# A change to a kernel

A Trainium2 kernel in Tile. Each change is traced through the code before it is run; then its result is given, and at the end why.

## The inputs

From the reference program:

~~~python
kernel_name = 'mk_gnn_ffn_d2_gnn_r8_7b97f5'
~~~

The reference program's inputs, by name, type and shape:

~~~text
x: float32 [1250, 512]
src: int32 [41250]
dst: int32 [41250]
edge_type_32: int32 [41250]
edge_weight1: float32 [41250, 1]
L0_gnn_bases: float32 [8, 512, 512]
L0_gnn_w_comp: float32 [32, 8]
L0_gnn_h_bias: float32 [512]
L0_ffn_w_gating: float32 [512, 16]
L0_ffn_w1: float32 [16, 512, 256]
L0_ffn_w2: float32 [16, 256, 512]
L1_gnn_wc: float32 [512, 512]
L1_gnn_wn: float32 [512, 512]
L1_gnn_bias: float32 [512]
L1_ffn_expert_weights: float32 [512, 2]
L1_ffn_expert_indices: int32 [512, 2]
L1_ffn_w1: float32 [8, 512, 256]
L1_ffn_w2: float32 [8, 256, 512]
~~~

## The kernel

This version passes the check below. Parts that the changes do not touch are left out, as marked.

~~~python
from contextlib import ExitStack
import concourse.bass as bass
import concourse.tile as tile
from concourse import mybir
from concourse.masks import make_identity
from concourse._compat import with_exitstack
F32 = mybir.dt.float32
F16 = mybir.dt.float16
BF16 = mybir.dt.bfloat16
I32 = mybir.dt.int32
U16 = mybir.dt.uint16
AF = mybir.ActivationFunctionType
ALU = mybir.AluOpType
AX = mybir.AxisListType
# ... lines 15 to 24 stand in the diff
KEEP = 3
EPS_LN = 1e-5
EPS_GATE = 1e-9
# ... lines 28 to 30 left out
def kernel_body(
    ctx: ExitStack,
    tc: tile.TileContext,
    x_in: bass.AP,
    src: bass.AP,
# ... lines 36 to 48 left out
    f1_indices: bass.AP,
    f1_w1: bass.AP,
    f1_w2: bass.AP,
    out: bass.AP,
):
    nc = tc.nc
    N, D = x_in.shape
    E = src.shape[0]
    R, NBASE = w_comp.shape
    NB = -(-N // P)
    KD = D // 128
# ... lines 60 to 65 stand in the diff
    CAP = float(max(min(N, int(N * 2 * 2.0 / NX)), 4))
    assert NCH * EP == E and KD * 128 == D and D <= 512 and NW * WN == NB * P
    assert T1 <= 512 and H0 == 256 and H1 == 256 and R == 32 and NBASE * WN == 128 and NW % 16 == 0
    assert CAP <= STRIDE and N <= 2048
    blocks = split(N, P)
# ... lines 71 to 73 left out
    assert T1 == NTB * P and H0 == H1 and SLOTS1 + 128 * NL <= N
    NH = STRIDE - SLOTS
    const = ctx.enter_context(tc.tile_pool(name="const", bufs=1))
    small = ctx.enter_context(tc.tile_pool(name="small", bufs=2))
    dram = ctx.enter_context(tc.tile_pool(name="dram", bufs=1, space=bass.MemoryType.DRAM))
    psum = ctx.enter_context(tc.tile_pool(name="psum", bufs=1, space=bass.MemoryType.PSUM))
    def mm_tile(name):
        return psum.tile([128, 512], F32, tag="mm", name=name, bufs=6)
    def tr_tile(name, dtype=F32):
        return psum.tile([128, 512 if dtype == F32 else 1024], dtype, tag="tr", name=name, bufs=2)
    def behind(ins, other, done=True):
        tc.add_manual_dep(ins.ins, other.ins.name, mybir.DependencyInfo(
# ... lines 86 to 92 stand in the diff
    tys = dram.tile([NW, WE], BF16, name="tys")
    xd = dram.tile([T1, D], F32, name="xd")
    yd = dram.tile([NX1 * SLOTS1, D], F32, name="yd")
    yl = dram.tile([NX1 * NL * 128, D], F32, name="yl")
    late1 = dram.tile([NX1, NL * 128], I32, name="late1")
    nsplit = split(N, -(-N // 3))
    def row_of(row, n):
        return bass.AP(tensor=row.tensor, offset=row.offset, ap=[[0, P], [1, n]])
    x = const.tile([P, NB, D], F32, name="x")
    ident = const.tile([P, P], F32, name="ident")
    ones_c = const.tile([P, 1], F32, name="ones_c")
    eps = const.tile([P, 1], F32, name="eps")
    ones = const.tile([P, P], F16, name="ones")
# ... lines 106 to 112 stand in the diff
    iota16 = pairs[:, 0, 0, :]
    kind = const.tile([P, 1], F32, name="kind")
    ids_far = const.tile([P, NX], F32, name="ids_far")
# ... lines 116 to 123 stand in the diff
    gat = const.tile([P, NB, 2], F32, name="gat")
    where = const.tile([P, NB, 2], I32, name="where")
    tok = const.tile([P, 3, NX], I32, name="tok")
    wpool = ctx.enter_context(tc.tile_pool(name="weights", bufs=NBASE))
# ... lines 128 to 134 stand in the diff
    def ln_scale(mv, nb, name, table=True):
        y = small.tile([P, NB], F32, tag="lny", name=f"y_{name}")[:, :nb]
        t = small.tile([P, NB], F32, tag="lnt", name=f"t_{name}")[:, :nb]
# ... lines 138 to 140 left out
        else:
            u = small.tile([P, NB], F32, tag="lnu", name=f"u_{name}")
            h = small.tile([P, NB], I32, tag="lnh", name=f"h_{name}")[:, :nb]
            nc.vector.tensor_scalar(u[:, :nb], mv[:, :nb, 1], EPS_LN, None, op0=ALU.add)
            nc.vector.tensor_scalar(h, u.bitcast(I32)[:, :nb], 1, None, op0=ALU.arith_shift_right)
# ... lines 146 to 163 left out
    def ln_stats(mv, i, b, name):
        st = small.tile([P, 6], F32, tag="st", name=f"st_{name}_{b}", bufs=3)
        nc.vector.bn_stats(st, x[:, b, :])
        nc.vector.bn_aggr(mv[:, i, :], st)
    def layernorm(pool, name, b):
        mv = small.tile([P, 1, 2], F32, tag="mv1", name=f"mv_{name}_{b}")
        ln_stats(mv, 0, b, name)
        y = ln_scale(mv, 1, f"{name}_{b}", name != "b")
        xn = pool.tile([P, D], F32, tag="xn", name=f"xn_{name}_{b}")
        nc.vector.tensor_scalar(xn, x[:, b, :], mv[:, 0, 0:1], y[:, 0:1], op0=ALU.subtract, op1=ALU.mult)
        return xn
    with tc.tile_pool(name="edges", bufs=1) as ep:
        dst_i = ep.tile([EP, NCH], I32, name="dst_i")
        src_i = ep.tile([EP, NCH], I32, name="src_i")
        typ_i = ep.tile([EP, NCH], I32, name="typ_i")
# ... lines 179 to 185 stand in the diff
        hand = tc.manual_schedule(engines={
            mybir.EngineType.DVE, mybir.EngineType.Activation, mybir.EngineType.Pool, mybir.EngineType.SP})
        hand.__enter__()
        first = nc.sync.dma_start(dst_i, cols)
# ... lines 190 to 203 left out
            if b0 < 6:
                behind(load, edges if b0 else first)
        nc.scalar.dma_start(comp, bass.AP(tensor=w_comp.tensor, offset=w_comp.offset,
# ... lines 207 to 214 stand in the diff
        kind_i = ep.tile([P, 1], I32, name="kind_i")
        for j in range(4):
            nc.gpsimd.iota(kind_i[j * R:(j + 1) * R], pattern=[[0, 1]], base=0, channel_multiplier=1)
        make_identity(nc, ident)
        own = ep.tile([128, 4], F32, name="own")
        nc.gpsimd.memset(own, 1.0)
        nc.gpsimd.affine_select(out=own, in_=own, compare_op=ALU.is_ge, fill=0.0, base=0,
                                pattern=[[-R, 4]], channel_multiplier=1)
# ... lines 223 to 231 stand in the diff
        nc.vector.memset(tail[:, :, 1], -1.0)
        nc.scalar.dma_start(pay[E:, :].rearrange("(p c) f -> p (c f)", p=128), tail.rearrange("p c f -> p (c f)"))
        nc.vector.memset(pairs, -8192.0)
        nc.vector.tensor_copy(wrow, wrow_i)
        nc.vector.tensor_copy(wcol, wcol_i)
        nc.vector.tensor_copy(pairs[:, 0, 0, :], iota_i[:, :WN])
        nc.vector.tensor_copy(pairs[:, 1, 1, :], iota_i[:, :WN])
        nc.vector.tensor_copy(iota, iota_i)
        nc.vector.tensor_scalar(ids_far, iota_i[:, :NX], -float(NX), None, op0=ALU.add)
        nc.vector.tensor_copy(number, number_i)
# ... lines 242 to 258 stand in the diff
        packed = nc.scalar.dma_start(
            pay[:E, :].rearrange("(p c) f -> p (c f)", p=EP), pk.rearrange("p c f -> p (c f)"))
        for load in loads[2:]:
# ... lines 262 to 264 left out
        nc.gpsimd.affine_select(out=before, in_=before, compare_op=ALU.is_gt, fill=0.0, base=0,
                                pattern=[[1, P]], channel_multiplier=-1)
        part = [ep.tile([128, NBASE], F32, name=f"part{i}") for i in range(2)]
        left = comp
        for i in range(3):
            cut = ep.tile([128, NBASE], BF16, name=f"cut{i}")
            nc.vector.tensor_copy(cut, left)
            nc.vector.tensor_tensor(diag[:, i], cut.unsqueeze(1).to_broadcast([128, 4, NBASE]),
                                    own.unsqueeze(2).to_broadcast([128, 4, NBASE]), ALU.mult)
# ... lines 274 to 290 stand in the diff
            y = ln_scale(mv[:, b0:b0 + nb], nb, f"a_{b0}")
# ... lines 292 to 304 stand in the diff
                nc.sync.dma_start(xa[b0 * P:, :], xn[:nl, 0, :])
        pts = {}
# ... lines 307 to 350 stand in the diff
        place = rp.tile([EP, 1], F32, name="place")
# ... lines 352 to 373 stand in the diff
        return e4, keep
    def rare_sums(rp, n):
        big = weights("big")
        rows1, ms = big[:EP, :D], big[:EP, D:2 * D]
        rowst = big[:, 2 * D:2 * D + KD * EP].rearrange("p (k e) -> p k e", k=KD)
# ... lines 379 to 385 stand in the diff
            nc.tensor.transpose(ptt[:R, :EP], typ, ident[:EP, :EP])
            tyt = rp.tile([R, EP], F32, name="tyt")
            nc.vector.tensor_copy(tyt, ptt[:R, :EP])
            comp1 = rp.tile([R, NBASE], F32, name="comp1")
            nc.sync.dma_start(comp1, w_comp)
            pcf = tr_tile("pcf")
            nc.tensor.matmul(pcf[:EP, :NBASE], tyt, comp1, start=True, stop=True)
            cf = rp.tile([EP, NBASE], F32, name="cf")
            nc.vector.tensor_scalar(cf, pcf[:EP, :NBASE], e4[:, 3:4], keep, op0=ALU.mult, op1=ALU.mult)
            from_i = rp.tile([EP, 1], I32, name="from_i")
            nc.vector.tensor_copy(from_i, e4[:, 0:1])
            nc.gpsimd.indirect_dma_start(
                out=rows1, out_offset=None, in_=xa[:, :],
                in_offset=bass.IndirectOffsetOnAxis(ap=from_i[:, 0:1], axis=0))
            prt = tr_tile("prt")
            for k in range(KD):
                nc.tensor.transpose(prt[:, k * EP:(k + 1) * EP], rows1[:, k * 128:(k + 1) * 128], ident[:EP, :EP])
            nc.vector.tensor_copy(rowst.rearrange("p k e -> p (k e)"), prt[:, :KD * EP])
            for i in range(NBASE):
                gb = weights(f"gb_{i}").rearrange("p (k o) -> p k o", k=KD)
                nc.sync.dma_start(gb, bases[i].rearrange("(k p) o -> p k o", p=128))
                pm = mm_tile(f"pm_{i}")
                for k in range(KD):
                    nc.tensor.matmul(pm[:EP, :D], rowst[:, k, :], gb[:, k, :], start=(k == 0), stop=(k == KD - 1))
                if i == 0:
                    nc.vector.tensor_scalar(ms, pm[:EP, :D], cf[:, i:i + 1], None, op0=ALU.mult)
                else:
                    nc.vector.scalar_tensor_tensor(ms, pm[:EP, :D], cf[:, i:i + 1], ms, op0=ALU.mult, op1=ALU.add)
            for b, (n0, nn) in enumerate(blocks):
                px = mm_tile(f"px_{b}")
                nc.vector.tensor_scalar(hd1[:, :nn], iota[:EP, n0:n0 + nn], e4[:, 1:2], None, op0=ALU.is_equal)
# ... lines 417 to 425 stand in the diff
            nc.vector.tensor_scalar(hd2, iota[:EP], e4[:, 1:2], None, op0=ALU.is_equal)
            for b, (n0, nn) in enumerate(blocks):
                cs = rp.tile([P, N], U16, name="cs")
                nc.sync.dma_start(cs, cnt[n0:n0 + P, :])
                for s, (s0, sn) in enumerate(nsplit):
                    pq = mm_tile(f"pq_{b}_{s}")
                    nc.tensor.matmul(pq[:nn, :sn], hd2[:, n0:n0 + nn], hs1[:, s0:s0 + sn], start=True, stop=True)
                    nc.vector.tensor_tensor(cs[:nn, s0:s0 + sn], pq[:nn, :sn], cs[:nn, s0:s0 + sn], ALU.add)
                nc.sync.dma_start(cnt[n0:n0 + P, :], cs)
    def expert_weights(name, w1, w2, after=None):
        t = weights(f"w_{name}")
        h = w1.shape[1]
        t1 = t[:, :KD * h].rearrange("p (k h) -> p k h", k=KD)
        t2 = t[:, KD * h:].rearrange("p (j d) -> p j d", j=h // 128)
        for load in (nc.sync.dma_start(t1, w1.rearrange("(k p) h -> p k h", p=128)),
                     nc.sync.dma_start(t2, w2.rearrange("(k p) d -> p k d", p=128))):
# ... lines 442 to 448 stand in the diff
        aggts = {b: None for b in range(NB)}
        aggts[0] = aggp.tile([128, KD, NBASE, P], F32, tag="aggt", name="aggt_0")
        rt = l0.enter_context(tc.tile_pool(name="route", bufs=1))
        rb = l0.enter_context(tc.tile_pool(name="routeb", bufs=1))
        kp = l0.enter_context(tc.tile_pool(name="blk", bufs=2))
        masks = rt.tile([P, NB, 2, NX], F16, name="masks")
        msum = rt.tile([P, NB + 1, 2 * NX], F16, name="msum")
        at = rt.tile([P, NB, 2], F32, name="at")
# ... lines 457 to 459 left out
        l0.enter_context(tc.manual_schedule(engines={mybir.EngineType.PE}))
        coefs, hotss, hotps, pouts, counts, otts, xns, xts = {}, {}, {}, {}, {}, {}, {}, {}
# ... lines 462 to 465 left out
        def route_turn(b):
            pt = tr_tile(f"pb_{b}")
# ... lines 468 to 471 left out
        def route_gates(b):
# ... lines 473 to 480 left out
            gates, rest, hit = row("gates"), row("rest"), row("hit")
# ... lines 482 to 500 left out
        def route_places(b):
            mine = masks[:, b].rearrange("p j e -> p (j e)")
            pin = tr_tile(f"pin_{b}")
# ... lines 504 to 507 left out
            nc.vector.tensor_reduce(at[:, b, :], pos, AX.X, ALU.add)
        def field(t, b):
            return t[:, :, 8 * b:8 * b + 8].rearrange("p c w -> p w c")
        def types(b):
# ... lines 512 to 519 stand in the diff
                for i in range(3):
                    nc.tensor.matmul(pc[:, g * 32:(g + 1) * 32], otts[b][:, g * 128:(g + 1) * 128],
                                     diag[:, i].rearrange("p j b -> p (j b)"), start=(i == 0), stop=(i == 2))
            coefs[b] = coef = kp.tile([P, 8, WC, NBASE], F32, tag="coef", name=f"coef_{b}")
            for o in range(2):
                nc.vector.tensor_tensor(
                    coef[:, o::2],
                    pc[:, o * WC * 32:(o + 1) * WC * 32].rearrange("p (c j b) -> p j c b", c=WC, j=4),
                    field(slot_n, b)[:, o::2].unsqueeze(3).to_broadcast([P, 4, WC, NBASE]), ALU.mult)
            hotss[b] = hot = kp.tile([P, 8, WC, WN], F16, tag="hot", name=f"hot_{b}")
            nc.vector.tensor_tensor(
# ... lines 531 to 542 stand in the diff
            if m0 == 0:
                pouts[b] = mm_tile(f"pout_{b}")
            for m in range(m0, m1):
                i, k = divmod(m, KD)
                nc.tensor.matmul(pouts[b][:nn, :D], aggts[b][:, k, i, :nn], bs[i][:, k, :],
                                 start=(m == 0), stop=(m == NBASE * KD - 1))
# ... lines 549 to 571 stand in the diff
                        hotss[b][:, w, cs, TN * q:TN * q + TN].unsqueeze(2).to_broadcast([P, n, NBASE, TN]), ALU.mult)
                return msgs, wt
            def gather_sum(b, w):
                msgs, wt = gather(b, w) if (b, w) not in ahead else ahead[(b, w)]
# ... lines 576 to 583 stand in the diff
                pt = tr_tile(f"pg_{b}_{w}")
                for k in range(KD):
                    nc.tensor.transpose(pt[:, k * 128:(k + 1) * 128], ag[:, k * 128:(k + 1) * 128], ident)
                for k in range(KD):
                    nc.scalar.copy(
                        aggts[b][:, k, :, w * WN:(w + 1) * WN].rearrange("p b (q t) -> p b q t", q=4),
                        pt[:, k * 128:(k + 1) * 128].rearrange("p (q b t) -> p b q t", q=4, b=NBASE))
# ... lines 591 to 629 stand in the diff
                for w in range(nw):
# ... lines 631 to 640 stand in the diff
                        store_counts(b, wp.tile([P, N], U16, tag="cs", name=f"cs_{b}", bufs=1))
                    if last is not None:
# ... lines 643 to 662 left out
        kept_hots = l0.enter_context(tc.tile_pool(name="kept_hots", bufs=4 * KEEP))
# ... lines 664 to 666 left out
        def seats(j, b0, b1):
# ... lines 668 to 676 left out
            for b in range(b0, b1):
                nc.vector.tensor_scalar(spot[:, b, j, :], iota[:, :STRIDE], at[:, b, j:j + 1], None, op0=ALU.is_equal)
        LB = NB - 1
        route_rows(LB - 1)
        product(LB, 0, 8)
        route_turn(LB - 1)
        product(LB, 8, 16)
        route_gates(LB - 1)
        product(LB, 16, 26)
        route_places(LB - 1)
# ... lines 687 to 696 stand in the diff
        nc.tensor.matmul(pall[:, :NX], ones, msum[:, NB, :NX], start=True, stop=True)
        kept = spots.tile([P, NX], F32, name="kept")
        nc.vector.tensor_scalar(kept, pall[:, :NX], CAP, None, op0=ALU.min)
        firsts = spots.tile([P, NB, NX], F32, name="firsts")
        nc.vector.tensor_tensor(firsts, masks[:, :, 1, :], kept.unsqueeze(1).to_broadcast([P, NB, NX]), ALU.mult)
        ahead = spots.tile([P, NB], F32, name="ahead")
        nc.vector.tensor_reduce(ahead, firsts, AX.X, ALU.add)
        nc.vector.tensor_tensor(at[:, :, 1], at[:, :, 1], ahead, ALU.add)
        seats(0, LB, NB)
# ... lines 706 to 715 left out
        nc.vector.tensor_scalar(idx, idx, float(NX), float(STRIDE), op0=ALU.add, op1=ALU.mult)
# ... lines 717 to 719 left out
        nc.vector.scalar_tensor_tensor(spill, at, float(SLOTS), fits, op0=ALU.is_ge, op1=ALU.mult)
# ... lines 721 to 726 left out
        room = aggp.tile([128, KD, NBASE, P], F32, tag="aggt", name="room")
        store_counts(LB, room.rearrange("p k b t -> p (k b t)").bitcast(U16)[:, :N], named)
    def fetch(pool, name, rows, index, n):
        pieces = split(n, 128)
        xg = pool.tile([128, len(pieces), D], F32, tag="xg", name=f"xg_{name}")
        for c, (c0, cn) in enumerate(pieces):
            nc.gpsimd.indirect_dma_start(
                out=xg[:cn, c, :], out_offset=None, in_=rows[:, :],
                in_offset=bass.IndirectOffsetOnAxis(ap=index(c, cn), axis=0))
        return xg
    def turned_rows(pool, name, xg, n):
        xgt = pool.tile([128, KD, n], F32, tag="xgt", name=f"xgt_{name}")
        for c, (c0, cn) in enumerate(split(n, 128)):
            pt = tr_tile(f"pt_{name}_{c}")
# ... lines 741 to 767 left out
    def some_weights(t, w1, w2, e):
        t1 = t[:, :KD * H0].rearrange("p (k h) -> p k h", k=KD)
# ... lines 770 to 789 left out
    with tc.tile_pool(name="slots", bufs=3) as gp:
        def rows_of(e):
            return fetch(gp, f"f0_{e}", xb, lambda c, cn: tok[:cn, c, e:e + 1], SLOTS)
        def choices():
# ... lines 794 to 828 left out
            for g in range(G1):
                seat = gp.tile([P, SLOTS1], F16, tag="seat", name=f"seat_{g}")
                nc.vector.tensor_scalar(seat, iota[:, :SLOTS1], at1[:, g:g + 1], None, op0=ALU.is_equal)
                for c, (c0, cn) in enumerate(split(SLOTS1, 128)):
                    nc.tensor.matmul(ptok[c][:cn, :NX1], seat[:, c0:c0 + cn], mine1[:, g, :],
                                     start=(g == 0), stop=(g == G1 - 1))
            for c, (c0, cn) in enumerate(split(SLOTS1, 128)):
                nc.vector.tensor_copy(tok1[:cn, c, :], ptok[c][:cn, :NX1])
            nc.vector.tensor_reduce(is1[:, 0:1], over, AX.X, ALU.add)
            pm = tr_tile("pm1")
            nc.tensor.matmul(pm[:1, 0:1], is1[:, 0:1], ones_c, start=True, stop=True)
            nc.vector.tensor_scalar(more1, pm[:1, 0:1], 0.0, None, op0=ALU.is_gt)
        with tc.manual_schedule(engines={mybir.EngineType.Pool}):
# ... lines 842 to 848 stand in the diff
                nc.sync.dma_start(late.rearrange("e s -> s e"), tok[:NH, SLOTS // 128, :])
                with tc.tile_pool(name="over", bufs=1) as vp:
                    with tc.For_i(0, n_more, 1) as e:
                        lt = vp.tile([NH, 1], I32, name="lt")
                        nc.sync.dma_start(lt, late[bass.ds(e, 1), :].rearrange("o s -> s o"))
                        t1, t2 = some_weights(vp.tile([128, KD * D], F32, name="wv"), f0_w1, f0_w2, e)
                        slots(vp, "more", fetch(vp, "more", xb, lambda c, cn: lt[:cn, 0:1], NH), NH, t1, t2,
                              lambda c0, cn: yg.rearrange("(e s) d -> e s d", e=NX)[
                                  bass.ds(e, 1), SLOTS + c0:SLOTS + c0 + cn, :].rearrange("o s d -> (o s) d"), AF.Relu)
        top = gp.tile([P, NB], F32, name="top", bufs=1)
        acc = gp.tile([P, N], F32, name="acc", bufs=1)
        for e in range(NX):
            t1, t2 = expert_weights(f"f0_{e}", f0_w1[e], f0_w2[e])
# ... lines 862 to 883 left out
        most = gp.tile([P, 1], F32, name="most", bufs=1)
        nc.vector.tensor_reduce(most, top, AX.X, ALU.max)
        nc.vector.tensor_scalar(most, most, 255.5, None, op0=ALU.is_gt)
# ... lines 887 to 891 left out
    with tc.tile_pool(name="sage", bufs=1) as sp, tc.tile_pool(name="rows", bufs=2) as fp, \
            tc.tile_pool(name="join", bufs=4) as jp:
# ... lines 894 to 897 left out
        def combine(b):
            for j in range(2):
                yr = jp.tile([P, D], F32, tag="yr", name=f"yr_{b}_{j}")
                nc.gpsimd.indirect_dma_start(
                    out=yr, out_offset=None, in_=yg[:, :],
                    in_offset=bass.IndirectOffsetOnAxis(ap=where[:, b, j:j + 1], axis=0))
# ... lines 904 to 914 left out
        def finish(b):
            n0, nn = blocks[b]
            pa = mm_tile(f"pal_{b}")
# ... lines 918 to 927 left out
        for b, (n0, nn) in enumerate(blocks):
# ... lines 929 to 932 left out
            pt = tr_tile(f"pt_c_{b}")
# ... lines 934 to 954 left out
    with tc.If(n_big > 0):
        with tc.tile_pool(name="high", bufs=1) as hp:
# ... lines 957 to 977 left out
    for b in range(NTB):
        held = mean(b)
# ... lines 980 to 992 left out
    def join(rows, index, weight):
        for b in range(NTB):
            for g in range(TOPK * b, TOPK * b + TOPK):
                yr = zp.tile([P, D], F32, tag="yr1", name=f"yr1_{g}")
                nc.gpsimd.indirect_dma_start(
                    out=yr, out_offset=None, in_=rows[:, :],
                    in_offset=bass.IndirectOffsetOnAxis(ap=index[:, g:g + 1], axis=0))
                nc.vector.scalar_tensor_tensor(x[:, b, :], yr, weight[:, g:g + 1], x[:, b, :], op0=ALU.mult, op1=ALU.add)
    n_more1 = nc.values_load(more1[0:1, 0:1], min_val=0, max_val=1)
    with tc.If(n_more1 > 0):
        with tc.tile_pool(name="over1", bufs=1) as vp:
# ... lines 1004 to 1013 left out
            with tc.For_i(0, NX1, 1) as e:
                lt = vp.tile([128, NL], I32, name="lt1")
                nc.sync.dma_start(lt, late1[bass.ds(e, 1), :].rearrange("o (c p) -> p (o c)", p=128))
                t1, t2 = some_weights(weights("wl"), f1_w1, f1_w2, e)
# ... lines 1018 to 1021 left out
            place = vp.tile([P, G1], F32, name="place")
# ... lines 1023 to 1035 left out
_OUTS = [((1250, 512), 'float32')]
def kernel(**inputs):
# ... lines 1038 to 1048 left out
    for i, (shape, dtype) in enumerate(_OUTS):
# ... lines 1050 to 1054 left out
    got = tuple(r.results[0][f"out_{i}_dram"] for i in range(len(_OUTS)))
    return got[0]
~~~

## The check

Each version is built for the chip and then run in the instruction-level simulator with its race detector on. The run must end, and the outputs must be finite and agree with the reference within bounds. A version can fail by a data race, a semaphore race, a deadlock, NaN or inf, wrong values, a read of memory that it has not written, or a refusal by the build. The simulator fills memory that was never written with NaN and refuses most reads of bytes that still belong to an earlier tile. Tile gives a tile its slot at its first write; tiles of one tag take their slots in the order in which the code first writes them, while other ready work may be reordered; a deadlock over slots is found when the kernel is built.

## Change 1, to the kernel above

~~~diff
--- before.py
+++ after.py
@@ -15,10 +15,11 @@
 P = 128
 EP = 125
 WN = 16
-WC = 5
+WC = 6
+CUT = (0, 80, 208, 336)
 TN = 4
-QLO = (0, 0, 1, 2)
-QHI = (1, 2, 3, 4)
+QLO = (0, 1, 3, 4)
+CC = 5
 SLOTS = 256
 STRIDE = 320
 SLOTS1 = 192
@@ -60,6 +61,8 @@
     NCH = E // EP
     NW = 8 * NB
     WE = WC * 128
+    HE = CUT[-1]
+    CE = CC * 128
     NX, _, H0 = f0_w1.shape
     NX1, _, H1 = f1_w1.shape
     T1, TOPK = f1_indices.shape
@@ -86,7 +89,7 @@
             mybir.DependencyClass.Sync if done else mybir.DependencyClass.NoSync, mybir.DependencyReason.DATA), reason="later")
     xa = dram.tile([N, D], F32, name="xa")
     xb = dram.tile([N, D], F32, name="xb")
-    pay = dram.tile([E + WE, 4], F32, name="pay")
+    pay = dram.tile([E + CE, 4], F32, name="pay")
     cnt = dram.tile([NB * P, N], U16, name="cnt")
     yg = dram.tile([NX * STRIDE, D], F32, name="yg")
     late = dram.tile([NX, NH], I32, name="late")
@@ -106,7 +109,7 @@
     before = const.tile([P, P], F16, name="before")
     iota = const.tile([P, N], F16, name="iota")
     wrow = const.tile([P, NW], F32, name="wrow")
-    wcol = const.tile([P, 1], F32, name="wcol")
+    wcol = const.tile([P, 2], F32, name="wcol")
     qlo = const.tile([P, WC], F32, name="qlo")
     qhi = const.tile([P, WC], F32, name="qhi")
     pairs = const.tile([P, 2, 2, WN], F32, name="pairs")
@@ -116,8 +119,9 @@
     number = const.tile([P, NB], F32, name="number")
     real = const.tile([P, NB], F32, name="real")
     wg = const.tile([128, KD, NX], F32, name="wg")
-    start_f = const.tile([NW, 1], F32, name="start_f")
+    start_f = const.tile([NW, 2], F32, name="start_f")
     trips = const.tile([1, 1], I32, name="trips")
+    trips_c = const.tile([1, 1], I32, name="trips_c")
     more = const.tile([1, 1], I32, name="more")
     rare = const.tile([1, 1], I32, name="rare")
     trips_f = const.tile([1, 1], F32, name="trips_f")
@@ -128,7 +132,8 @@
     l0 = ExitStack()
     hold = l0.enter_context(tc.tile_pool(name="hold", bufs=1))
     slot_i = hold.tile([P, WC, NW], I32, name="slot_i")
-    slot_s = hold.tile([P, WC, NW], F32, name="slot_s")
+    cnt_s = hold.tile([P, CC, NW], F32, name="cnt_s")
+    cnt_d = hold.tile([P, CC, NW], F32, name="cnt_d")
     slot_d = hold.tile([P, WC, NW], F32, name="slot_d")
     slot_n = hold.tile([P, WC, NW], F32, name="slot_n")
     diag = hold.tile([128, 3, 4, NBASE], BF16, name="diag")
@@ -179,7 +184,7 @@
         norm = ep.tile([EP, NCH], F32, name="norm")
         comp = ep.tile([128, NBASE], F32, name="comp")
         pk = weights("pk")[:EP, :NCH * 4].rearrange("p (c f) -> p c f", f=4)
-        tail = ep.tile([128, WC, 4], F32, name="tail")
+        tail = ep.tile([128, CC, 4], F32, name="tail")
         mv = ep.tile([P, NB, 2], F32, name="mv")
         iota_i = weights("iota_i").bitcast(I32)[:, :N]
         cols = dst.rearrange("(p c) -> p c", p=EP)
@@ -207,8 +212,8 @@
                                           ap=[[0, 4], [NBASE, R], [1, NBASE]]))
         wrow_i = ep.tile([P, NW], I32, name="wrow_i")
         nc.gpsimd.iota(wrow_i, pattern=[[WN, NW]], base=0, channel_multiplier=0)
-        wcol_i = ep.tile([P, 1], I32, name="wcol_i")
-        nc.gpsimd.iota(wcol_i, pattern=[[0, 1]], base=0, channel_multiplier=WN)
+        wcol_i = ep.tile([P, 2], I32, name="wcol_i")
+        nc.gpsimd.iota(wcol_i, pattern=[[WN // 2, 2]], base=0, channel_multiplier=WN)
         nc.gpsimd.iota(iota_i, pattern=[[1, N]], base=0, channel_multiplier=0)
         number_i = ep.tile([P, NB], I32, name="number_i")
         nc.gpsimd.iota(number_i, pattern=[[P, NB]], base=0, channel_multiplier=1)
@@ -223,9 +228,12 @@
         nc.gpsimd.affine_select(out=own, in_=own, compare_op=ALU.is_ge, fill=0.0, base=R - 1,
                                 pattern=[[R, 4]], channel_multiplier=-1)
         for c in range(WC):
-            held = [q for q in range(4) if QLO[q] <= c <= QHI[q]]
+            held = [q for q in range(4) if QLO[q] <= c <= QLO[q] + 1]
             nc.gpsimd.memset(qlo[:, c:c + 1], float(TN * min(held)))
             nc.gpsimd.memset(qhi[:, c:c + 1], float(TN + TN * max(held)))
+            if c % 3 == 0:
+                nc.gpsimd.affine_select(out=qlo[:, c:c + 1], in_=qlo[:, c:c + 1], compare_op=ALU.is_gt, fill=8192.0,
+                                        base=CUT[1], pattern=[[0, 1]], channel_multiplier=-1)
         nc.vector.memset(ones_c, 1.0)
         nc.vector.memset(eps, EPS_LN)
         nc.vector.memset(tail, 0.0)
@@ -242,17 +250,21 @@
         nc.vector.tensor_scalar(real, number_i, float(N), None, op0=ALU.is_lt)
         nc.vector.tensor_copy(kind, kind_i)
         nc.vector.tensor_copy(pk[:, :, 1], dst_i)
-        below = ep.tile([EP, NW], F32, name="below")
-        nc.vector.tensor_scalar(below, wrow[:EP], pk[:, 0, 1:2], None, op0=ALU.is_gt)
+        below = ep.tile([EP, 2, NW], F32, name="below")
         pr = tr_tile("pr")
-        nc.tensor.matmul(pr[:NW, 0:1], below, ones_c[:EP], start=True, stop=True)
-        row_f = ep.tile([NW, 1], F32, name="row_f")
-        row_i = ep.tile([NW, 1], I32, name="row_i")
-        nc.vector.tensor_scalar(row_f, pr[:NW, 0:1], -1.0, 0.0, op0=ALU.add, op1=ALU.max)
+        for h in range(2):
+            nc.vector.tensor_scalar(below[:, h, :], wrow[:EP], pk[:, 0, 1:2], -float(WN // 2 * h),
+                                    op0=ALU.subtract, op1=ALU.is_gt)
+            nc.tensor.matmul(pr[:NW, h:h + 1], below[:, h, :], ones_c[:EP], start=True, stop=True)
+        row_f = ep.tile([NW, 2], F32, name="row_f")
+        row_i = ep.tile([NW, 2], I32, name="row_i")
+        nc.vector.tensor_scalar(row_f, pr[:NW, 0:2], -1.0, 0.0, op0=ALU.add, op1=ALU.max)
         nc.vector.tensor_copy(row_i, row_f)
-        rows = ep.tile([NW, NCH], I32, name="rows")
-        nc.gpsimd.indirect_dma_start(
-            out=rows, out_offset=None, in_=cols, in_offset=bass.IndirectOffsetOnAxis(ap=row_i[:, 0:1], axis=0))
+        rows = ep.tile([NW, 2, NCH], I32, name="rows")
+        for h in range(2):
+            nc.gpsimd.indirect_dma_start(
+                out=rows[:, h, :], out_offset=None, in_=cols,
+                in_offset=bass.IndirectOffsetOnAxis(ap=row_i[:, h:h + 1], axis=0))
         nc.vector.tensor_copy(pk[:, :, 0], src_i)
         nc.vector.tensor_copy(pk[:, :, 2], typ_i)
         nc.vector.tensor_copy(pk[:, :, 3], norm)
@@ -274,17 +286,21 @@
             if i < 2:
                 nc.vector.tensor_tensor(part[i], left, cut, ALU.subtract)
                 left = part[i]
-        lower = ep.tile([NW, NCH], F32, name="lower")
-        nc.vector.tensor_scalar(lower, rows, wcol[:NW], None, op0=ALU.is_lt)
+        lower = ep.tile([NW, 2, NCH], F32, name="lower")
+        for h in range(2):
+            nc.vector.tensor_scalar(lower[:, h, :], rows[:, h, :], wcol[:NW, h:h + 1], None, op0=ALU.is_lt)
         nc.vector.tensor_reduce(start_f, lower, AX.X, ALU.add)
         nc.vector.scalar_tensor_tensor(start_f, row_f, float(NCH), start_f, op0=ALU.mult, op1=ALU.add)
-        start_i = ep.tile([NW, 1], I32, name="start_i")
-        nc.vector.tensor_copy(start_i, start_f)
-        pw = ep.tile([NW, WE, 4], F32, name="pw")
-        nc.gpsimd.indirect_dma_start(
-            out=pw.rearrange("w e f -> w (e f)"), out_offset=None, in_=pay[:, :],
-            in_offset=bass.IndirectOffsetOnAxis(ap=start_i[:, 0:1], axis=0))
-        pwt = ep.tile([NW, WE], BF16, name="pwt")
+        start_i = ep.tile([NW, 3], I32, name="start_i")
+        nc.vector.tensor_copy(start_i[:, :2], start_f)
+        nc.vector.tensor_scalar(start_i[:, 2:], start_f[:, 0:1], float(HE), None, op0=ALU.add)
+        pw = ep.tile([NW, CE, 4], F32, name="pw")
+        pw1 = ep.tile([NW, HE, 4], F32, name="pw1")
+        for h, t in enumerate((pw[:, :HE, :], pw1, pw[:, HE:, :])):
+            nc.gpsimd.indirect_dma_start(
+                out=t.rearrange("w e f -> w (e f)"), out_offset=None, in_=pay[:, :],
+                in_offset=bass.IndirectOffsetOnAxis(ap=start_i[:, h:h + 1], axis=0))
+        pwt = ep.tile([NW, WC, 128], BF16, name="pwt")
         for b0, nb in groups:
             for b in range(b0, b0 + nb):
                 ln_stats(mv, b, b, "a")
@@ -292,13 +308,15 @@
             shift = small.tile([P, NB], F32, tag="shift", name=f"shift_{b0}")
             nc.vector.scalar_tensor_tensor(shift[:, :nb], mv[:, b0:b0 + nb, 0], -1.0, y, op0=ALU.mult, op1=ALU.mult)
             if b0 == 6:
-                nc.vector.tensor_copy(pwt, pw[:, :, 2])
+                for h, t in enumerate((pw, pw1)):
+                    nc.vector.tensor_copy(pwt[:, 3 * h, :], t[:, :128, 2])
+                    nc.vector.tensor_copy(pwt[:, 3 * h + 1:3 * h + 3, :].rearrange("w c e -> w (c e)"), t[:, CUT[1]:HE, 2])
             xn = weights(f"xn_a_{b0}")[:, :nb * D].rearrange("p (b d) -> p b d", b=nb)
             for b in range(b0, b0 + nb):
                 i = b - b0
                 nc.scalar.activation(xn[:, i, :], x[:, b, :], AF.Identity, bias=shift[:, i:i + 1], scale=y[:, i:i + 1])
             if b0 == 6:
-                nc.sync.dma_start(tys, pwt)
+                nc.sync.dma_start(tys, pwt.rearrange("w c e -> w (c e)"))
             if nb == 3:
                 nc.sync.dma_start(xa[b0 * P:(b0 + nb) * P, :].rearrange("(b p) d -> p b d", p=P), xn)
             else:
@@ -307,44 +325,40 @@
         for f in (0, 1, 3):
             pts[f] = pt = (tr_tile if f else mm_tile)(f"ps_{f}")
             for c in range(WC):
-                nc.tensor.transpose(pt[:, c * NW:(c + 1) * NW], pw[:, c * 128:(c + 1) * 128, f], ident[:NW, :NW])
+                e0 = CUT[c % 3]
+                nc.tensor.transpose(pt[:, c * NW:(c + 1) * NW], (pw1 if c > 2 else pw)[:, e0:e0 + 128, f], ident[:NW, :NW])
         got = {f: pt[:, :WC * NW].rearrange("p (c w) -> p c w", c=WC) for f, pt in pts.items()}
         nc.scalar.copy(slot_i, got[0])
         nc.vector.tensor_tensor(slot_d, got[1], wrow.unsqueeze(1).to_broadcast([P, WC, NW]), ALU.subtract)
-        nc.scalar.copy(slot_s, got[0])
         nc.vector.tensor_copy(slot_n, got[3])
-        every = [P, WC, NW]
-        hit = ep.tile(every, F32, name="hit")
-        upper = ep.tile(every, F32, name="upper")
-        nc.vector.tensor_tensor(hit, slot_d, qlo.unsqueeze(2).to_broadcast(every), ALU.is_ge)
-        nc.vector.tensor_tensor(upper, slot_d, qhi.unsqueeze(2).to_broadcast(every), ALU.is_lt)
-        nc.vector.tensor_tensor(hit, hit, upper, ALU.mult)
-        nc.vector.scalar_tensor_tensor(slot_d, slot_d, 4096.0, hit, op0=ALU.add, op1=ALU.mult)
-        nc.vector.tensor_scalar(slot_d, slot_d, -4096.0, None, op0=ALU.add)
-        hits = ep.tile([P, 1], F32, name="hits")
-        nc.vector.tensor_reduce(hits, hit.rearrange("p c w -> p (c w)"), AX.X, ALU.add)
-        pn = tr_tile("pn")
-        nc.tensor.matmul(pn[:1, 0:1], hits, ones_c, start=True, stop=True)
-        nc.vector.tensor_scalar(trips, pn[:1, 0:1], float(E), float(NCH), op0=ALU.is_lt, op1=ALU.mult)
-        nc.vector.tensor_scalar(trips_f, pn[:1, 0:1], float(E), None, op0=ALU.is_lt)
+        for f in range(2):
+            pt = mm_tile(f"pu_{f}")
+            for c in range(CC):
+                nc.tensor.transpose(pt[:, c * NW:(c + 1) * NW], pw[:, c * 128:(c + 1) * 128, f], ident[:NW, :NW])
+            part = pt[:, :CC * NW].rearrange("p (c w) -> p c w", c=CC)
+            if f:
+                nc.vector.tensor_tensor(cnt_d, part, wrow.unsqueeze(1).to_broadcast([P, CC, NW]), ALU.subtract)
+            else:
+                nc.scalar.copy(cnt_s, part)
         nc.sync.dma_start(wg, w_gating.rearrange("(k p) e -> p k e", p=128))
         hand.__exit__(None, None, None)
     def edge_setup(rp, room):
-        spread = room[:NW, :NW]
-        nc.vector.tensor_scalar(spread, ident[:NW, :NW], start_f, None, op0=ALU.mult)
-        allw = room[:NW, NW:NW + P]
+        spread = room[:NW, :2 * NW].rearrange("w (h v) -> w h v", h=2)
+        for h in range(2):
+            nc.vector.tensor_scalar(spread[:, h, :], ident[:NW, :NW], start_f[:, h:h + 1], None, op0=ALU.mult)
+        allw = room[:NW, 2 * NW:2 * NW + P]
         nc.vector.memset(allw, 1.0)
         at_i = rp.tile([P, 1], I32, name="at_i")
         nc.gpsimd.iota(at_i, pattern=[[0, 1]], base=0, channel_multiplier=NCH)
         at = rp.tile([P, 1], F32, name="at")
         nc.vector.tensor_copy(at, at_i)
-        return spread, allw, at, room[:EP, NW + P:2 * NW + P], room[:EP, 2 * NW + P:3 * NW + P]
-    def edge_column(rp, c, spread, allw, at, own, far):
+        return spread, allw, at, rp.tile([EP, NW], F32, name="own"), rp.tile([EP, NW], F32, name="far")
+    def edge_column(rp, c, sums, spread, allw, at, own, far):
         e4 = rp.tile([EP, 4], F32, name="e4")
         nc.sync.dma_start(
             e4, pay[:E, :].rearrange("(p c) f -> p c f", p=EP)[:, bass.ds(c, 1), :].rearrange("p o f -> p (o f)"))
         pst = tr_tile("pst")
-        nc.tensor.matmul(pst[:, :NW], allw, spread, start=True, stop=True)
+        nc.tensor.matmul(pst[:, :2 * NW], allw, spread.rearrange("w h v -> w (h v)"), start=True, stop=True)
         nc.vector.tensor_scalar(far, wrow[:EP], e4[:, 1:2], None, op0=ALU.subtract)
         nc.vector.tensor_scalar(own, far, -float(WN), None, op0=ALU.is_gt)
         nc.vector.scalar_tensor_tensor(own, far, 0.0, own, op0=ALU.is_le, op1=ALU.mult)
@@ -352,22 +366,22 @@
         nc.vector.tensor_tensor(far, far, own, ALU.mult)
         nc.vector.tensor_reduce(place, far, AX.X, ALU.add)
         nc.vector.tensor_scalar(place, place, -1.0, None, op0=ALU.mult)
-        nc.vector.tensor_tensor(own, own, pst[:EP, :NW], ALU.mult)
-        off = rp.tile([EP, 1], F32, name="off")
-        nc.vector.tensor_reduce(off, own, AX.X, ALU.add)
-        nc.vector.tensor_tensor(off, at[:EP], off, ALU.subtract)
         took = rp.tile([EP, 1], F32, name="took")
         nc.vector.memset(took, 0.0)
         fit = rp.tile([EP, 1], F32, name="fit")
         low = rp.tile([EP, 1], F32, name="low")
-        for ch in range(WC):
-            nc.vector.tensor_scalar(fit, off, float(128 * ch), None, op0=ALU.is_ge)
-            nc.vector.scalar_tensor_tensor(fit, off, float(128 * ch + 128), fit, op0=ALU.is_lt, op1=ALU.mult)
-            nc.vector.tensor_tensor(low, place, qlo[:EP, ch:ch + 1], ALU.is_ge)
-            nc.vector.tensor_tensor(fit, fit, low, ALU.mult)
-            nc.vector.tensor_tensor(low, place, qhi[:EP, ch:ch + 1], ALU.is_lt)
-            nc.vector.tensor_tensor(fit, fit, low, ALU.mult)
-            nc.vector.tensor_tensor(took, took, fit, ALU.add)
+        off = rp.tile([EP, 1], F32, name="off")
+        for h in range(2 if sums else 1):
+            nc.vector.tensor_tensor(far, own, pst[:EP, h * NW:(h + 1) * NW], ALU.mult)
+            nc.vector.tensor_reduce(off, far, AX.X, ALU.add)
+            nc.vector.tensor_tensor(off, at[:EP], off, ALU.subtract)
+            takes = [(CUT[i], CUT[i + 1], 8 * h + 4 * max(i - 1, 0), 8 * h + 4 * min(i + 1, 2)) for i in range(3)]
+            for e0, e1, t0, t1 in takes if sums else [(0, CE, 0, WN)]:
+                nc.vector.tensor_scalar(fit, off, float(e0), None, op0=ALU.is_ge)
+                nc.vector.scalar_tensor_tensor(fit, off, float(e1), fit, op0=ALU.is_lt, op1=ALU.mult)
+                nc.vector.scalar_tensor_tensor(fit, place, float(t0), fit, op0=ALU.is_ge, op1=ALU.mult)
+                nc.vector.scalar_tensor_tensor(fit, place, float(t1), fit, op0=ALU.is_lt, op1=ALU.mult)
+                nc.vector.tensor_tensor(took, took, fit, ALU.add)
         keep = rp.tile([EP, 1], F32, name="keep")
         nc.vector.tensor_scalar(keep, took, -1.0, 1.0, op0=ALU.mult, op1=ALU.add)
         nc.vector.tensor_scalar(at, at, 1.0, None, op0=ALU.add)
@@ -379,7 +393,7 @@
         hd1 = big[:EP, 3 * D:3 * D + P]
         setup = edge_setup(rp, big[:, 3 * D + P:])
         with tc.For_i(0, n, 1) as c:
-            e4, keep = edge_column(rp, c, *setup)
+            e4, keep = edge_column(rp, c, True, *setup)
             typ = rp.tile([EP, R], F32, name="typ")
             nc.vector.tensor_scalar(typ, iota[:EP, :R], e4[:, 2:3], None, op0=ALU.is_equal)
             ptt = tr_tile("ptt")
@@ -417,9 +431,9 @@
                 nc.tensor.matmul(px[:nn, :D], hd1[:, :nn], ms, start=True, stop=True)
                 nc.vector.tensor_add(x[:nn, b, :], px[:nn, :D], x[:nn, b, :])
     def rare_counts(rp, n):
-        setup = edge_setup(rp, rp.tile([P, 3 * NW + P], F32, name="room"))
+        setup = edge_setup(rp, rp.tile([P, 2 * NW + P], F32, name="room"))
         with tc.For_i(0, n, 1) as c:
-            e4, keep = edge_column(rp, c, *setup)
+            e4, keep = edge_column(rp, c, False, *setup)
             hs1 = rp.tile([EP, N], F16, name="hs1")
             nc.vector.tensor_scalar(hs1, iota[:EP], e4[:, 0:1], keep, op0=ALU.is_equal, op1=ALU.mult)
             hd2 = rp.tile([EP, N], F16, name="hd2")
@@ -442,7 +456,7 @@
             if after is not None:
                 behind(load, after)
         return t1, t2
-    parts = [(q, c) for q in range(4) for c in range(QLO[q], QHI[q] + 1)]
+    parts = [(q, QLO[q] + i) for q in range(4) for i in range(2)]
     rounds = sorted(range(len(parts)), key=lambda i: (parts[i][1] - QLO[parts[i][0]], parts[i][0]))
     with l0:
         aggp = l0.enter_context(tc.tile_pool(name="agg", bufs=2))
@@ -512,8 +526,8 @@
             turned = kp.tile([128, 2 * WE], BF16, tag="turned", bufs=1, name=f"turned_{b}")
             nc.sync.dma_start(turned, bass.AP(
                 tensor=tys.tensor, offset=tys.offset + 8 * b * WE, ap=[[2 * WE, 4], [0, R], [1, 2 * WE]]))
-            otts[b] = ott = kp.tile([128, 2 * WE], BF16, tag="ott", bufs=1, name=f"ott_{b}")
-            nc.vector.tensor_scalar(ott, turned, kind, None, op0=ALU.is_equal)
+            otts[b] = turned
+            nc.vector.tensor_scalar(turned, turned, kind, None, op0=ALU.is_equal)
         def coefficients(b):
             pc = tr_tile(f"pco_{b}")
             for g in range(2 * WC):
@@ -531,12 +545,12 @@
                 hot, field(slot_d, b).unsqueeze(3).to_broadcast([P, 8, WC, WN]),
                 iota16.unsqueeze(1).unsqueeze(1).to_broadcast([P, 8, WC, WN]), ALU.is_equal)
         def pair_targets(b):
-            hotps[b] = hotp = kp.tile([P, 8, WC, 2 * WN], F16, tag="hotp", name=f"hotp_{b}", bufs=1)
+            hotps[b] = hotp = kp.tile([P, 8, CC, 2 * WN], F16, tag="hotp", name=f"hotp_{b}", bufs=1)
             for o in range(2):
                 ins = nc.vector.tensor_tensor(
-                    hotp[:, o::2], field(slot_d, b)[:, o::2].unsqueeze(3).to_broadcast([P, 4, WC, 2 * WN]),
+                    hotp[:, o::2], field(cnt_d, b)[:, o::2].unsqueeze(3).to_broadcast([P, 4, CC, 2 * WN]),
                     pairs[:, o].rearrange("p a t -> p (a t)").unsqueeze(1).unsqueeze(1).to_broadcast(
-                        [P, 4, WC, 2 * WN]), ALU.is_equal)
+                        [P, 4, CC, 2 * WN]), ALU.is_equal)
             return ins
         def product(b, m0, m1):
             n0, nn = blocks[b]
@@ -549,23 +563,28 @@
             if m1 == NBASE * KD:
                 nc.vector.tensor_add(x[:nn, b, :], pouts[b][:nn, :D], x[:nn, b, :])
         with ExitStack() as ls:
-            mp = ls.enter_context(tc.tile_pool(name="msg", bufs=14))
+            mp = ls.enter_context(tc.tile_pool(name="msg", bufs=13))
             wp = ls.enter_context(tc.tile_pool(name="win", bufs=2))
             op = ls.enter_context(tc.tile_pool(name="hots", bufs=8))
             zero = wp.tile([P, 128], F32, name="zero", bufs=1)
             nc.vector.memset(zero, 0.0)
             bias = wp.tile([P, D], F32, name="bias0", bufs=1)
             nc.sync.dma_start(bias, row_of(h_bias, D))
+            def rows_in(c):
+                return CUT[1] if c % 3 == 0 else 128
+            def order_of(c):
+                return (c % 3, c)
             def gather(b, w):
                 msgs = [mp.tile([P, D], F32, tag="msg", name=f"msg_{b}_{w}_{c}") for c in range(WC)]
-                for c in range(WC):
+                for c in sorted(range(WC), key=order_of):
+                    n = rows_in(c)
                     nc.gpsimd.indirect_dma_start(
-                        out=msgs[c], out_offset=None, in_=xa[:, :],
-                        in_offset=bass.IndirectOffsetOnAxis(ap=slot_i[:, c, 8 * b + w:8 * b + w + 1], axis=0))
+                        out=msgs[c][:n], out_offset=None, in_=xa[:, :],
+                        in_offset=bass.IndirectOffsetOnAxis(ap=slot_i[:n, c, 8 * b + w:8 * b + w + 1], axis=0))
                 wt = wp.tile([P, len(parts), NBASE, TN], F32, tag="wt", name=f"wt_{b}_{w}")
                 for q in range(4):
-                    n = QHI[q] - QLO[q] + 1
-                    cs = slice(QLO[q], QHI[q] + 1)
+                    n = 2
+                    cs = slice(QLO[q], QLO[q] + 2)
                     a = parts.index((q, QLO[q]))
                     nc.vector.tensor_tensor(
                         wt[:, a:a + n], coefs[b][:, w, cs].unsqueeze(3).to_broadcast([P, n, NBASE, TN]),
@@ -576,8 +595,9 @@
                 pa = mm_tile(f"pa_{b}_{w}")
                 for i in rounds:
                     q, c = parts[i]
-                    nc.tensor.matmul(pa[32 * q:32 * q + 32, :D], wt[:, i].rearrange("p b t -> p (b t)"), msgs[c],
-                                     start=(c == QLO[q]), stop=(c == QHI[q]))
+                    n = rows_in(c)
+                    nc.tensor.matmul(pa[32 * q:32 * q + 32, :D], wt[:n, i].rearrange("p b t -> p (b t)"), msgs[c][:n],
+                                     start=(c == QLO[q]), stop=(c == QLO[q] + 1))
                 ag = wp.tile([P, D], F32, tag="ag", name=f"ag_{b}_{w}")
                 return ag, nc.scalar.copy(ag, pa[:, :D])
             def turn(b, w, ag):
@@ -591,39 +611,52 @@
             def count(b, i, op):
                 if i == 0:
                     counts[b] = [mm_tile(f"pc_{b}_{s}") for s in range(3)]
-                o, c = divmod(i, WC)
+                o, c = divmod(i, CC)
                 hots = []
                 for j in range(4):
                     h = op.tile([P, N], F16, tag="hs", name=f"hs_{b}_{i}_{j}")
                     w = 8 * b + 2 * j + o
-                    one_hot = nc.vector.tensor_scalar(h, iota, slot_s[:, c, w:w + 1], None, op0=ALU.is_equal)
+                    one_hot = nc.vector.tensor_scalar(h, iota, cnt_s[:, c, w:w + 1], None, op0=ALU.is_equal)
                     if b == 0 and i < 2:
                         behind(one_hot, begun[0], False)
                     hots.append(h)
                 for s, (s0, sn) in enumerate(nsplit):
                     for j in range(4):
                         nc.tensor.matmul(counts[b][s][32 * j:32 * j + 32, :sn], hotps[b][:, 2 * j + o, c, :],
-                                         hots[j][:, s0:s0 + sn], start=(i == 0), stop=(i == 2 * WC - 1))
+                                         hots[j][:, s0:s0 + sn], start=(i == 0), stop=(i == 2 * CC - 1))
             def store_counts(b, cs, after=None):
                 for s, (s0, sn) in enumerate(nsplit):
                     copy = nc.vector.tensor_copy(cs[:, s0:s0 + sn], counts[b][s][:, :sn])
                     if after is not None:
                         behind(copy, after)
                 nc.sync.dma_start(cnt[b * P:(b + 1) * P, :], cs)
+            def check_slots(field, least, most, name):
+                every = list(field.shape)
+                held = op.tile([P, N], F16, tag="hs", name=f"held_{name}").bitcast(F32)[:, :every[1] * every[2]]
+                upper = op.tile([P, N], F16, tag="hs", name=f"upper_{name}").bitcast(F32)[:, :every[1] * every[2]]
+                hit, up = (t.rearrange("p (c w) -> p c w", w=NW) for t in (held, upper))
+                nc.vector.tensor_tensor(hit, field, least.to_broadcast(every), ALU.is_ge)
+                nc.vector.tensor_tensor(up, field, most.to_broadcast(every), ALU.is_lt)
+                nc.vector.tensor_tensor(hit, hit, up, ALU.mult)
+                hits = small.tile([P, 1], F32, tag="hits", name=f"hits_{name}")
+                nc.vector.tensor_reduce(hits, held, AX.X, ALU.add)
+                return hits
             begun = []
             with tc.manual_schedule(engines={mybir.EngineType.DVE, mybir.EngineType.Pool}):
                 types(0)
                 coefficients(0)
                 ahead = {(0, w): gather(0, w) for w in range(2)}
                 begun.append(pair_targets(0))
-                n_trips = nc.values_load(trips[0:1, 0:1], min_val=0, max_val=NCH)
-                with tc.If(n_trips > 0):
-                    with tc.tile_pool(name="rest", bufs=1) as rp:
-                        rare_sums(rp, n_trips)
             bs = [weights(f"base{i}").rearrange("p (k o) -> p k o", k=KD) for i in range(NBASE)]
             last = None
             for b, (n0, nn) in enumerate(blocks):
                 nw = -(-nn // WN)
+                if b == 1:
+                    with tc.manual_schedule(engines={mybir.EngineType.DVE, mybir.EngineType.Pool}):
+                        n_trips = nc.values_load(trips[0:1, 0:1], min_val=0, max_val=NCH)
+                        with tc.If(n_trips > 0):
+                            with tc.tile_pool(name="rest", bufs=1) as rp:
+                                rare_sums(rp, n_trips)
                 nc.vector.tensor_add(x[:, b, :], x[:, b, :], bias)
                 if b:
                     aggts[b] = aggp.tile([128, KD, NBASE, P], F32, tag="aggt", name=f"aggt_{b}")
@@ -631,10 +664,20 @@
                     ag, done = gather_sum(b, w)
                     if w == 0 and b:
                         pair_targets(b)
+                    if b == 0 and w == 1:
+                        hits = (check_slots(slot_d, qlo.unsqueeze(2), qhi.unsqueeze(2), "s"),
+                                check_slots(cnt_d, qlo[:, 1:2].unsqueeze(2), qhi[:, 5:6].unsqueeze(2), "c"))
+                    if b == 0 and w == 3:
+                        pn = tr_tile("pn")
+                        for i, t in enumerate(hits):
+                            nc.tensor.matmul(pn[:1, i:i + 1], t, ones_c, start=True, stop=True)
+                        for i, t in enumerate((trips, trips_c)):
+                            nc.vector.tensor_scalar(t, pn[:1, i:i + 1], float(E), float(NCH), op0=ALU.is_lt, op1=ALU.mult)
+                        nc.vector.tensor_scalar(trips_f, pn[:1, 1:2], float(E), None, op0=ALU.is_lt)
                     follow = (b, w + 1) if w + 1 < nw else (b + 1, 0)
                     if follow[0] < NB and follow not in ahead:
                         ahead[follow] = gather(*follow)
-                    steps = 2 * WC - (KEEP if b == NB - 1 else 0)
+                    steps = 2 * CC - (KEEP if b == NB - 1 else 0)
                     for i in range(steps * max(w - 1, 0) // (nw - 1), steps * w // (nw - 1)):
                         count(b, i, op)
                     if w == nw - 1 and b < NB - 1:
@@ -687,10 +730,10 @@
         product(LB, 26, NBASE * KD)
         seats(0, 0, LB)
         route_rows(LB)
-        for i in range(2 * WC - KEEP, 2 * WC - 1):
+        for i in range(2 * CC - KEEP, 2 * CC - 1):
             count(LB, i, kept_hots)
         route_turn(LB)
-        count(LB, 2 * WC - 1, kept_hots)
+        count(LB, 2 * CC - 1, kept_hots)
         route_gates(LB)
         route_places(LB)
         pall = tr_tile("pall")
@@ -842,7 +885,7 @@
             xgs = {e: rows_of(e) for e in range(3)}
             n_rare = nc.values_load(rare[0:1, 0:1], min_val=0, max_val=2)
             with tc.If(n_rare > 0):
-                n_trips2 = nc.values_load(trips[0:1, 0:1], min_val=0, max_val=NCH)
+                n_trips2 = nc.values_load(trips_c[0:1, 0:1], min_val=0, max_val=NCH)
                 with tc.tile_pool(name="rest2", bufs=1) as rp:
                     rare_counts(rp, n_trips2)
                 n_more = nc.values_load(more[0:1, 0:1], min_val=0, max_val=NX)
~~~

### Trace

1. The hunks in order.
 - Constants: `WC` 5→6, `CUT`, new `QLO`, `CC = 5`. So WE = 768, HE = 336, CE = 640.
 - `pay` gets E+640 rows, as before.
 - `wcol`, `start_f` become two wide; `trips_c` is new; `slot_s` goes, `cnt_s` and `cnt_d` come.
 - `tail`, `wcol_i`, `qlo`/`qhi` with an `affine_select`.
 - `below`, `row_f`, `rows`, `lower`, `start_i`, `pw`, `pw1`, `pwt`: starts per half window and three indirect loads of `pay`.
 - Transposes into tags "mm" and "tr"; masking and the hit count leave the edge phase.
 - `edge_setup`, `edge_column`: two halves, `own`/`far` in `rp`.
 - `types` compares in place; `hotp` uses CC; "msg" 14→13; 80-row gathers.
 - `check_slots` in tag "hs", `pn` at b = 0, w = 3.
 - `rare_sums` moves from before `bs = [weights(...)...]` to the start of b = 1.
 - Counting loops use CC; `rare_counts` uses `trips_c`.

2. Half starts. `below` is wrow − dst > −8h, that is first dst < wrow + 8h, and `wcol` is 16w + 8h. Row count minus one times NCH plus the `lower` count is the first edge with dst ≥ 16w + 8h. For window 79 there is none: row 124, count NCH, start E, which lands in the tail (dst −1). The two matmuls write columns 0 and 1 of `pr`, each with start=True. The second clears written bits over the bank but no data, as the Trainium skill's PSUM page states, and neither accumulates later.

3. Are the indirect reads inside `pay`? Loads take start0 for 336 edges, start1 for 336, start0+336 for 304. The furthest end is E + 640, exactly the row count. The tail store covers 128·5 = 640 rows. In bounds.

4. Chunks. c = 0..2 use `pw` at 0, 80, 208; c = 3..5 use `pw1` at the same places, ending at 336. `pwt` takes :128 for chunk 0 and 80:336 (256 values) for chunks 1 and 2, so types agree with slots. PSUM columns: 6·80 = 480 and 5·80 = 400, both ≤ 512. `pw` is fully written by loads 0 and 2 before the count transposes.

5. Does losing the −4096 mask count an edge twice? Chunk 0 overlaps chunk 1 on rows 80..127, but `rows_in(0)` is 80 and both `wt[:n, i]` and `msgs[c][:n]` stop there. Parts are (0,0),(0,1),(1,1),(1,2),(2,3),(2,4),(3,4),(3,5). A half-1 edge in chunk 2 has place ≥ 8, while only quarter 1 reads chunk 2, columns 4..7. No double use. For counts, any value outside 0..15 matches neither iota nor −8192.

6. PSUM groups in `gather_sum`: rounds do (0,0),(1,1),(2,3),(3,4) with start, then (0,1),(1,2),(2,4),(3,5) with stop. Each quadrant has one start and one stop. Rows 80..127 of a message are never written in chunks 0 and 3 and never read.

7. Trip test. `qlo` = 0,0,4,8,8,12 and `qhi` = 4,8,8,12,16,16; 80 − p > 0 keeps rows 0..79 for c = 0, 3, otherwise 8192. `qlo[:, 1:2]` = 0 and `qhi[:, 5:6]` = 16 serve the count check. `held` as F32 has 625 columns against 480 and 400. Two `hits` tiles sit in bufs=2. `trips` is written at b = 0, w = 3, before the load at b = 1. `takes` repeats the same limits: (0,80,0,4), (80,208,0,8), (208,336,4,8) plus 8h.

8. Room and in-place work. `room` in `big` has 2048 − 1664 = 384 columns; 2·80 + 128 = 288 fit. `turned` has one slot and is read by the same matmuls that read `ott`. In the layer phase, hold +2560, coef and hot +1024, turned/ott −2048, msg −2048, wt −768 bytes: a net fall. Messages: two windows take 12 of 13 slots, and the third window is gathered after the first's matmuls are issued.

9. Now the moved block. `rare_sums` takes `weights("big")` and then `weights(f"gb_{i}")`. The pool is `bufs=NBASE`, 8 slots. Before the change the order was big, gb_0..gb_7, then base0..base7, so every rare tile was dead before a base was written. Now `bs` is requested first, and the block runs after all eight windows of b = 0. Requesting takes no slot; the first write does. Question: are the bases written before b = 1?

10. The writes of `bs` are not printed. What is printed narrows them. `product(b, ...)` reads `bs[i][:, k, :]` for all eight bases. After the loop `product(LB, 0, 8)` to `product(LB, 26, NBASE * KD)` handle block 9 only, while `route_rows(LB - 1)` follows the loop directly and needs block 8's product. So block b−1's product falls in turn b, and block 0's in turn 1. All eight bases must be loaded by then. `ag, done = gather_sum(b, w)` hands out a copy instruction per window, and no printed line uses `done`; turn 0 has eight windows for eight bases.

11. If the loads stand in turn 0, base0..base7 fill all 8 slots. Their last readers are the `product(LB, 26, ...)` matmuls, after the loop. `big` is first written inside the `tc.If` of turn 1 (`edge_setup`'s spread), so it needs a slot that frees only after matmuls placed behind the block. PE is under `manual_schedule`, and the block's own matmuls stand ahead of those readers. That is a cycle over slots, independent of whether the branch is taken at run time. If the loads stand in turn 1 after the block, the order is the old one and nothing hangs.

12. Other effects of the move: x receives the rare sums by addition before block 0's product, so values agree. Counts of block 0 are copied out by `store_counts` at w = 7, freeing three "mm" banks before the block's `pm` and `px`. No fault there.

13. Weighing: indices, masks, PSUM groups and space close. The one open place is the tag of `weights`: the block that needs nine tiles of an eight-slot pool now follows the request for eight tiles that live to the end of the layer. The base loads are left out; the need for all bases in turn 1 makes turn 0 their likelier place, though not proved. The forecast is a slot deadlock found at build, with a pass as the alternative.

Verdict before the run: it deadlocks (chance of passing: 42 in 100).

### Result

The version deadlocked.

~~~text
DeadlockException: Deadlock detected!
Tile hot_3_2731 (needed by I-2732, InstTensorTensor from kernel.py::544) is waiting for a slot of tag 'hot' of pool 'blk' (bufs=2); all of that tag's slots are held by hot_1_1073, hot_2_1979.
Tile turned_3_2447 (needed by I-2448, InstDMACopy from kernel.py::527) is waiting for a slot of tag 'turned' of pool 'blk' (bufs=1); all of that tag's slots are held by turned_2_1695.
Tile wt_1_2_1486 (needed by I-1487, InstTensorTensor from kernel.py::589) is waiting for a slot of tag 'wt' of pool 'win' (bufs=2); all of that tag's slots are held by wt_1_0_1111, wt_1_1_1437.
Tile big_1191 (needed by I-1187, BassTileConditionalBlock from kernel.py::657) is waiting for a slot of tag 'w' of pool 'weights' (bufs=8); all of that tag's slots are held by base0_527, base1_528, base2_529, base3_530, base4_531, base5_532, base6_533, base7_534.
Tile hs_1_2_0_1642 (needed by I-1643, InstTensorScalarPtr from kernel.py::619) is waiting for a slot of tag 'hs' of pool 'hots' (bufs=8); all of that tag's slots are held by hs_1_0_0_1494, hs_1_0_1_1496, hs_1_0_2_1498, hs_1_0_3_1500, hs_1_1_0_1568, hs_1_1_1_1570, hs_1_1_2_1572, hs_1_1_3_1574.
Tile hotp_2_2094 (needed by I-2095, InstTensorTensor from kernel.py::550) is waiting for a slot of tag 'hotp' of pool 'blk' (bufs=1); all of that tag's slots are held by hotp_1_1410.
Tile msg_1_2_3_1465 (needed by I-1473, InstDMACopy from kernel.py::581) is waiting for a slot of tag 'msg' of pool 'msg' (bufs=13); all of that tag's slots are held by msg_1_0_0_1087, msg_1_0_1_1088, msg_1_0_2_1089, msg_1_0_3_1090, msg_1_0_4_1091, msg_1_0_5_1092, msg_1_1_0_1413, msg_1_1_1_1414, msg_1_1_2_1415, msg_1_1_3_1416, msg_1_1_4_1417, msg_1_1_5_1418, msg_1_2_0_1462.
If the tiles on a line above must be live at the same time, raise bufs= for their tag or give some of them another tag.
  line 1095, in kernel: with _tile.TileContext(nc) as tc:
~~~

## Trying a fix

Steps 9 and 11 found it: `big_1191`, needed by the conditional block of line 657, waits for tag 'w' (bufs=8), and `base0_527` to `base7_534` hold all eight slots. The repair must need no ninth weight slot: reuse `bs`, and put `big` in the spare "aggt" slot.

~~~diff
--- before.py
+++ after.py
@@ -388,5 +388,5 @@
         return e4, keep
     def rare_sums(rp, n):
-        big = weights("big")
+        big = aggp.tile([128, KD, NBASE, P], F32, tag="aggt", name="big").rearrange("p k b t -> p (k b t)")
         rows1, ms = big[:EP, :D], big[:EP, D:2 * D]
         rowst = big[:, 2 * D:2 * D + KD * EP].rearrange("p (k e) -> p k e", k=KD)
@@ -417,9 +417,7 @@
             nc.vector.tensor_copy(rowst.rearrange("p k e -> p (k e)"), prt[:, :KD * EP])
             for i in range(NBASE):
-                gb = weights(f"gb_{i}").rearrange("p (k o) -> p k o", k=KD)
-                nc.sync.dma_start(gb, bases[i].rearrange("(k p) o -> p k o", p=128))
                 pm = mm_tile(f"pm_{i}")
                 for k in range(KD):
-                    nc.tensor.matmul(pm[:EP, :D], rowst[:, k, :], gb[:, k, :], start=(k == 0), stop=(k == KD - 1))
+                    nc.tensor.matmul(pm[:EP, :D], rowst[:, k, :], bs[i][:, k, :], start=(k == 0), stop=(k == KD - 1))
                 if i == 0:
                     nc.vector.tensor_scalar(ms, pm[:EP, :D], cf[:, i:i + 1], None, op0=ALU.mult)
~~~

The block now takes nothing from `weights`. At its place only `aggt_0` holds one of two "aggt" slots; `big` takes the other and frees it before `aggt_1` is written. Its 4096 columns exceed the 1952 used, and no pool grows. The eight bases were first written before `big`, by slot order; that each was loaded whole, in the layout of `gb`, is likely. A hidden second fault remains the main risk, so a pass is favoured. Chance of passing: 79 in 100.

The patched version passed the check.

The run confirms that the slot cycle is gone and no second fault shows; the patched version was not run on a chip. The patch cures the fault and keeps the block at b = 1. It gives up the spare "aggt" slot there: `aggt_1` waits for `big`. The try called it likely that left-out lines load each base whole; no result tells whether the rare branch ran. The hunks were not tested apart.

## Why change 1 failed

The rule comes from the code and the build message: `weights` tiles share eight slots of tag 'w' in first-write order, and a slot frees only after its tile's last use, for the bases here the last reader. Before the change the block stood ahead of `bs`, so `big` and the `gb` tiles were finished with before the bases needed their slots.

On a chip. The build stops while the instructions are being ordered, so no program exists and nothing reaches a chip.

The trace in hindsight. One sentence of step 11 is false in detail: `product(LB, 26, ...)` is the last reader of base6 and base7 only, since `i, k = divmod(m, KD)` with KD = 4 makes `product(LB, 0, 8)` the last reader of base0 and base1, and the two calls between them the last readers of base2 to base5. All these calls stand after the loop, so the conclusion holds. Steps 9 to 11 decided it. Recounting supports the other sums: a net fall of 1280 bytes in step 8, 288 of 384 columns of room, and E + 640 as the furthest row.

Step 10 inferred from printed lines where the bases are loaded. The message settles that doubt, because bases hold all eight slots while `big` waits. The failing version never reached a run; the patched version passed, which bears out its values and space for the check's inputs, but does not show that the rare path ran.

To carry over. When a conditional block that takes tiles from a shared pool is moved later, list which tiles of that tag are first written before its new place and where their last readers stand. If they fill that tag's slots and their last readers stand behind the block on an engine with fixed order that the block also uses, the build deadlocks even for a branch never taken. Earlier reads of those tiles do not free the slots.
